# A change to a kernel

A Trainium2 kernel in raw Bass. Each change is traced through the code before it is run; then its result is given, and at the end why.

## The inputs

The reference program's inputs, by name, type and shape:

~~~text
x: float32 [8, 128, 512]
itok_B_0_7: int32 [8]
itok_B_0_2: int32 [8]
L0_cond_W: float32 [512, 512]
L0_cond_Wr: float32 [8, 512]
L0_cond_A: float32 [8, 16, 512]
L0_cond_B: float32 [8, 512, 16]
L0_attn_in_proj_w: float32 [18560, 512]
L0_attn_conv_w: float32 [10240, 1, 4]
L0_attn_conv_b: float32 [10240]
L0_attn_dt_bias: float32 [128]
L0_attn_A_log: float32 [128]
L0_attn_D: float32 [128]
L0_attn_norm_weight: float32 [8192]
L0_attn_out_proj_w: float32 [512, 8192]
L0_cond2_W: float32 [512, 512]
L0_cond2_lora_A: float32 [5, 512, 32]
L0_cond2_lora_B_w: float32 [512, 32]
L0_ffn_rmsnorm_weight: float32 [512]
L0_ffn_Wg: float32 [1376, 512]
L0_ffn_Wu: float32 [1376, 512]
L0_ffn_Wd: float32 [512, 1376]
~~~

## The kernel

This version passes the check below. Parts that the changes do not touch are left out, as marked.

~~~python
import concourse.bass as bass
from concourse import mybir
from contextlib import ExitStack
F32 = mybir.dt.float32
F32R = mybir.dt.float32r
BF16 = mybir.dt.bfloat16
I32 = mybir.dt.int32
ALU = mybir.AluOpType
ACT = mybir.ActivationFunctionType
AX = mybir.AxisListType
P = 128
NB, SEQ, DM = 8, 128, 512
TOK = NB * SEQ
HALF = TOK // 2
KT = DM // P
NH, HP = 128, 64
NG, NS = 8, 128
INTER = NH * HP
CT = INTER // P
GT = CT // NG
TAPS = 4
PAD = TAPS - 1
# ... lines 23 to 25 left out
NL, RL = 5, 32
FF = 1376
FT = (FF + P - 1) // P
FP = FT * P
FR = FF - (FT - 1) * P
GU = 4 * (NG - 2)
DT = DM // P
CHUNKS = [(0, 512), (512, 512), (1024, FF - 1024)]
QMAX = 127.0
ROUND = 12582912.0
ROUTE_DIFF = 15
DT_SP, DT_PARTS = 9, 15
COND_LOADS = 16 * 4
NORM_STEPS, H_STEPS = 6, 4
FFN_LOADS = 16 * 11
WQ = 4
BURSTS = {0: 0, 4: 1}
DVE_TURN = (1, 2, 5, 6)
def cut(start, size):
    return slice(start, start + size) if isinstance(start, int) else bass.ds(start, size)
def need(eng, sem, count):
    if isinstance(count, int) and count <= 0:
        return
    eng.wait_ge(sem, count)
def build(nc, x_tok, x_t, lang_ids, label_ids, cond_wt, cond_rt, cond_at, cond_bt, in_w, conv_w, conv_b,
          dt_bias, a_log, d_col, norm_col, out_wt, cond2_wt, lora_at, lora_bt, rms_w, w_gate_up, w_down, out):
    ctx = ExitStack()
    with ctx:
# ... lines 54 to 64 left out
        def sem(name):
            return ctx.enter_context(nc.semaphore(name))
# ... lines 67 to 75 left out
        ncol = sb("ncol", [P, CT], F32)
# ... lines 77 to 80 left out
        ws = sb("ws", [P, GU + DT], F32)
        wstat = sb("wstat", [P, 4], F32)
        at_gu = room(4 * DM)
        gu_raw = sb("gu_raw", [P, DM], F32, at_gu)
# ... lines 85 to 87 left out
        G = sb("G", [P, NG, NB, SEQ], F32)
# ... lines 89 to 99 left out
        wo_hi = sb("wo_hi", [P, GT // 2, DM], F32R)
        wo_lo = sb("wo_lo", [P, GT // 2, DM], F32R)
        wo_raw = [sb(f"wo_raw{i}", [P, DM], F32) for i in range(2)]
# ... lines 103 to 111 left out
        X = sb("X", [P, NB, P], F32)
        at_lm = room(8 * TOK)
        LM = sb("LM", [P, 2, TOK], F32, at_lm)
        at_sq = room(8 * TOK)
        wo_hi2 = sb("wo_hi2", [P, GT // 2, DM], F32R, at_lm)
        wo_lo2 = sb("wo_lo2", [P, GT // 2, DM], F32R, at_wraw)
# ... lines 118 to 138 left out
        au, ex, lg, u = (sb(n, [P, TOK], F32, at_xg + 4 * TOK * i) for i, n in enumerate(["au", "ex", "lg", "u"]))
        one_e, back, inv, zero = (sb(n, [P, TOK], F32, at_xg + 4 * TOK * (4 + i))
                                  for i, n in enumerate(["one_e", "back", "inv", "zero"]))
        sp = sb("sp", [P, TOK], F32, at_lm)
        xa = sb("xa", [P, TOK], F32, at_lm + 4 * TOK)
        parts = sb("parts", [P, 3, TOK], BF16, at_wo)
        hpar = sb("hpar", [P, 4], F32, at_s + 4 * NB * 14)
        wd_raw = sb("wd_raw", [P, FP], F32, at_xg)
# ... lines 147 to 170 left out
        low = fb("low", [P, RL], F32)
        lowt = fb("lowt", [RL, P], F32)
        sqx = fb("sqx", [P, DM], F32)
        fst = fb("fst", [P, 16], F32)
        xscale, hscale = fb("xscale", [P, NB], F32), fb("hscale", [P, NB], F32)
        x3 = fb("x3", [P, DM], F32)
# ... lines 177 to 179 left out
        us = fb("us", [P, FF], F32)
# ... lines 181 to 183 left out
        assert at_f[0] <= nc.sbuf_usable_end
        gu_dram = nc.dram_tensor("gu_dram", [P, GU, KT, P], BF16).ap()
        wd_dram = nc.dram_tensor("wd_dram", [P, FT, DM], BF16).ap()
        ws_dram = nc.dram_tensor("ws_dram", [GU + DT, P], F32).ap()
        seg_rows = nc.dram_tensor("seg_rows", [3, NH, TOK], BF16).ap()
        psA = ctx.enter_context(nc.psum_tensor("psA", [P, TOK], F32))
        psB = ctx.enter_context(nc.psum_tensor("psB", [P, TOK], F32))
        psC = ctx.enter_context(nc.psum_tensor("psC", [P, TOK], F32))
        psX = ctx.enter_context(nc.psum_tensor("psX", [P, HALF], F32))
        psO = ctx.enter_context(nc.psum_tensor("psO", [P, HALF], F32))
        conv_ps = [psA, psB]
        tail_ps = [psX[:]] + [ps[:, half * HALF:(half + 1) * HALF] for ps in (psA, psB, psC) for half in range(2)]
# ... lines 196 to 198 left out
        wo_loaded = [sem("wo_loaded0"), sem("wo_loaded1")]
# ... lines 200 to 206 left out
        dt_done, dt_act, dt_dve, dtT_done, dts_done = (sem("dt_done"), sem("dt_act"), sem("dt_dve"), sem("dtT_done"),
# ... lines 208 to 211 left out
        g_ready, g_done = sem("g_ready"), sem("g_done")
        seg_ready, scan_done, decay_done, lm_done = sem("seg_ready"), sem("scan_done"), sem("decay_done"), sem("lm_done")
# ... lines 214 to 220 stand in the diff
                                                    sem("wdt_done"))
        turned_stored = sem("turned_stored")
        gu_loaded, gu_steps, gut_ready, gut_done = (sem("gu_loaded"), sem("gu_steps"), sem("gut_ready"),
                                                    sem("gut_done"))
        wd_rounded, gu_rounded, norm_rounded = sem("wd_rounded"), sem("gu_rounded"), sem("norm_rounded")
# ... lines 226 to 229 left out
        norm_steps, q1t_ready, q1t_done = sem("norm_steps"), sem("q1t_ready"), sem("q1t_done")
        gu_ready, chunk_scaled, silu_done, prod_done = (sem("gu_ready"), sem("chunk_scaled"), sem("silu_done"),
                                                        sem("prod_done"))
        low_steps, h_steps, h_rounded, out_steps = sem("low_steps"), sem("h_steps"), sem("h_rounded"), sem("out_steps")
# ... lines 234 to 236 left out
        def _(sp_):
            def load_w(w, slot):
                need(sp_, w_lo_done, w - 1)
                sp_.dma_start(w_raw[slot][:], in_w[cut(w, 1)].rearrange("a p k c -> (a p) k c")).then_inc(w_loaded[slot], 16)
            def load_wo(v, slot):
                need(sp_, wo_lo_done, v - 1)
                sp_.dma_start(wo_raw[slot][:], out_wt[cut(v * P, P)]).then_inc(wo_loaded[slot], 16)
            def load_rows(g):
                need(sp_, rows_kept, g)
                for r in range(3):
                    sp_.dma_start(rows_next[2 * GT * r:2 * GT * (r + 1), :], seg_rows[r, cut(2 * GT * g, 2 * GT), :]
# ... lines 248 to 258 left out
            sp_.dma_start(hpar[:, 0:1], dt_bias.rearrange("(h a) -> h a", a=1)).then_inc(par_loaded, 16)
            sp_.dma_start(hpar[:, 1:2], a_log.rearrange("(h a) -> h a", a=1)).then_inc(par_loaded, 16)
# ... lines 261 to 263 left out
            sp_.dma_start(ncol[:], norm_col).then_inc(par_loaded, 16)
# ... lines 265 to 267 left out
            def wd_tile(m):
                sp_.dma_start(wd_raw[:], w_down[cut(m * P, P)]).then_inc(wd_loaded, 16)
            def wd_store(m):
                need(sp_, wdt_done, 2 * m + 2)
                sp_.dma_start(wd_dram[:, :, cut(m * P, P)], wd_t[:]).then_inc(turned_stored, 16)
            sp_.wait_ge(dt_dve, DT_PARTS)
            wd_tile(0)
            for r in range(3):
                sp_.dma_start(seg_rows[r], parts[:, r, :]).then_inc(seg_stored, 16)
# ... lines 277 to 289 left out
            def group(g, first, last):
                for c in range(GT):
# ... lines 292 to 296 left out
                    if not first and not last and c in DVE_TURN:
# ... lines 298 to 303 left out
                        sp_.dma_start(gu_raw[:], w_gate_up[cut(i * P, P)]).then_inc(gu_loaded, 16)
# ... lines 305 to 315 left out
                if last:
                    sp_.wait_ge(gu_steps, WQ * GU)
                    sp_.dma_start(ws_dram.rearrange("t p -> p t"), ws[:], allow_slow_non_contiguous=True).then_inc(ws_stored, 16)
# ... lines 319 to 324 left out
            sp_.wait_ge(lm_done, 4 * CT)
            sp_.wait_ge(gate_ready, CT)
            sp_.wait_ge(turned_stored, 16 * (DT + GU))
# ... lines 328 to 335 left out
            sp_.dma_start(wd_s[:], spread_of(flat[GU * P:GU * P + DM]).to_broadcast([P, DM])).then_inc(ffn_loaded, 16)
# ... lines 337 to 340 left out
            with sp_.Fori(0, NB) as t:
                sp_.wait_ge(out_steps, 2 * t + 2)
                sp_.dma_start(out[cut(t, 1)].rearrange("b s d -> (b s) d"),
                              acc[:, cut(t, 1), :].rearrange("p a d -> p (a d)")).then_inc(stored, 16)
            sp_.wait_ge(stored, 16 * NB)
        @block.gpsimd
        def _(pool):
# ... lines 348 to 359 left out
            def low_part(w, slot):
                need(pool, w_hi_done, w + 1)
                nc.gpsimd.tensor_tensor(w_lo[slot][:], w_raw[slot][:], w_hi[slot][:].bitcast(F32),
                                        ALU.subtract).then_inc(w_lo_done, 1)
            for w in range(4):
                low_part(w, w % 2)
# ... lines 366 to 374 stand in the diff
                        if tile == 0:
                            need(pool, ssq_ready, g)
                            nc.gpsimd.tensor_tensor(sqsum[:], xg[:, 0, :], xg[:, 0, :], ALU.mult).then_inc(sq_steps, 1)
                        else:
                            need(pool, sq_steps, base + 2 * tile - 1)
# ... lines 380 to 385 stand in the diff
                        nc.gpsimd.tensor_tensor(r_col[:, 2 * NB:3 * NB], r_col[:, 0:NB], r_col[:, NB:2 * NB],
                                                ALU.pow).then_inc(rms_done, 1)
# ... lines 388 to 390 left out
                        low_part(21 + 2 * n, 1)
            group(0, True, False)
# ... lines 393 to 398 stand in the diff
            with pool.Fori(0, NB) as t:
                root(t)
        @block.scalar
        def _(act):
            def split_w(slot, pair):
                need(act, w_loaded[slot], 16 * pair + 16)
                nc.scalar.activation(w_hi[slot][:], w_raw[slot][:], ACT.Copy).then_inc(w_hi_done, 1)
            def conv_in(q, i, ps, used):
                need(act, conv_ready, q + 1)
                need(act, conv_taps, PAD * (q + 1 - used))
                nc.scalar.activation(pre[i][:, :, PAD:PAD + SEQ], ps[:].rearrange("p (b l) -> p b l", b=NB),
                                     ACT.Copy).then_inc(conv_evac, 1)
                need(act, conv_done, q + 1 - used)
                nc.scalar.activation(cv[i][:], ps[:], ACT.Identity, bias=cb[:, cut(q, 1)],
                                     scale=cw[:, cut(q, 1), PAD]).then_inc(conv_evac, 1)
# ... lines 414 to 416 left out
            nc.scalar.activation(stat["e"][:], stat["diff"][:], ACT.Exp).then_inc(route_exp, 1)
            for half, ps in enumerate((psX, psO)):
                act.wait_ge(gt_done, half + 1)
                nc.scalar.activation(gts[:, half * HALF:(half + 1) * HALF], ps[:], ACT.Copy).then_inc(gt_copied, 1)
            for o, ps in enumerate((psB, psC, psA, psB)):
                act.wait_ge(h_done, o + 1)
                nc.scalar.activation(h_hi[:, o, :], ps[:], ACT.Copy).then_inc(h_hi_done, 1)
            act.wait_ge(par_loaded, 16 * 7)
            nc.scalar.activation(hpar[:, 2:3], hpar[:, 1:2], ACT.Exp).then_inc(dt_act, 1)
            act.wait_ge(dt_done, 1)
            nc.scalar.activation(au[:], psA[:], ACT.Abs, bias=hpar[:, 0:1]).then_inc(dt_act, 1)
            act.wait_ge(dt_act, 2)
            nc.scalar.activation(ex[:], au[:], ACT.Exp, scale=-1.0).then_inc(dt_act, 1)
            act.wait_ge(dt_act, 3)
            act.wait_ge(dve_consts, 2)
            nc.scalar.activation(lg[:], ex[:], ACT.Ln, bias=ones[:, 0:1]).then_inc(dt_act, 1)
            split_w(0, 1)
            def rounding(x, q, inv_, steps, first, rounded, at, part):
                if part == 0:
                    need(act, steps, first)
                    nc.scalar.activation(x, x, ACT.Copy, scale=inv_, bias=ROUND).then_inc(rounded, 1)
                else:
                    need(act, rounded, at + 1)
                    nc.scalar.activation(q, x, ACT.Copy, bias=-ROUND).then_inc(rounded, 1)
            def wd_round(m, part):
                if part and (not isinstance(m, int) or m):
                    need(act, wdt_ready, 2 * m)
                rounding(wd_raw[:], wd_q[:], wstat[:, 1:2], wd_steps, WQ * (m + 1), wd_rounded, 2 * m, part)
            def keep_rows(g):
                need(act, rows_loaded, 48 * (g + 1))
                need(act, seg_ready, 4 * GT * g)
                nc.scalar.activation(rows[:], rows_next[:], ACT.Copy).then_inc(rows_kept, 1)
            def bc_group(g, m=None, ahead=None):
                for i in range(2):
# ... lines 451 to 453 left out
                    if m is not None and i == 0:
# ... lines 455 to 462 left out
                bc_group(g)
            bc_group(3, 0)
# ... lines 465 to 483 stand in the diff
                need(act, xg_done, GT * gp + 4 + 4 * half)
                u_ = 2 * NB * gp + NB * half + t
                if t >= 2 or close:
                    need(act, o_ready, u_ - 1)
                nc.scalar.activation(xh[t % 2][:], xg[:, 4 * half:4 * half + 4, t * P:(t + 1) * P],
                                     ACT.Copy).then_inc(xh_done, 1)
            def group(g, first, last):
                for c in range(GT):
# ... lines 492 to 497 stand in the diff
                            split_w(0, 10 + n)
# ... lines 499 to 507 stand in the diff
                    if not last and c == GT - 1:
                        keep_rows(g + 1)
                    if burst is not None:
# ... lines 511 to 516 left out
                    if burst is not None:
                        xg_high(g - 1, burst, 3)
# ... lines 519 to 524 stand in the diff
                        gu_round(4 * (g - 1) + turn, 1)
                    if not last or 21 + 2 * n < NW:
                        split_w(1, 10 + n)
                    if burst is not None:
                        for t in range(4, NB):
                            xg_high(g - 1, burst, t)
                    if not first or c >= 4:
# ... lines 532 to 535 left out
            group(NG - 1, False, True)
            act.wait_ge(y_ready, CT)
# ... lines 538 to 543 stand in the diff
                nc.scalar.activation(x1s[:], acc[:, cut(t, 1), :].rearrange("p a d -> p (a d)"), ACT.Copy).then_inc(x1s_done, 1)
            def x_turned(t):
# ... lines 546 to 548 left out
                nc.scalar.activation(x1t[:].rearrange("p k c -> p (k c)"), psX[:], ACT.Copy).then_inc(x1t_done, 1)
            def low_turned(t):
                need(act, lowt_ready, t + 1)
                nc.scalar.activation(lowt[:], psO[0:RL, 256:256 + P], ACT.Copy, scale=0.5).then_inc(lowt_done, 1)
            def mean_squared(t):
                need(act, x2_ready, t + 1)
                nc.scalar.activation(sqx[:], psC[:, 0:DM], ACT.Square, accum_out=fst[:, 0:1]).then_inc(ssqf_done, 1)
            def norm_round(t):
                for part in range(2):
                    rounding(x3[:], q1[:], fst[:, 4:5], norm_steps, NORM_STEPS * (t + 1), norm_rounded, 2 * t, part)
            def ffn(t):
# ... lines 560 to 564 left out
                for i, (a, m) in enumerate(CHUNKS):
# ... lines 566 to 569 left out
                for part in range(2):
                    rounding(us[:], q2[:, 0:FF], fst[:, 7:8], h_steps, H_STEPS * (t + 1), h_rounded, 2 * t, part)
                    if adapt:
                        (low_turned, mean_squared)[part](t + 2)
# ... lines 574 to 590 left out
        def _(dve):
# ... lines 592 to 597 left out
            V.tensor_tensor(pick[:], ident[0:48, 0:16], ident[0:48, 16:32], ALU.add).then_inc(dve_consts, 1)
# ... lines 599 to 602 left out
            V.tensor_tensor(pick[:], pick[:], ident[0:48, 32:48], ALU.add).then_inc(dve_consts, 1)
            V.tensor_copy(ident_b[:], ident[:]).then_inc(dve_consts, 1)
            count = [0]
            def step(ins):
                count[0] += 1
                ins.then_inc(route, 1)
                dve.wait_ge(route, count[0])
# ... lines 610 to 616 left out
            step(V.scalar_tensor_tensor(S["logit"][:], S["eq"][:], 5.0,
                                        psX[:, 0:NB * NE].rearrange("p (b e) -> p b e", b=NB), ALU.mult, ALU.add))
            def best(src, mx, key, one):
                step(V.tensor_reduce(T[mx][:], src[:], AX.X, ALU.max))
                step(V.tensor_tensor(S["eq"][:], src[:], wide(T[mx][:]), ALU.is_equal))
                step(V.tensor_tensor(S["key"][:], S["eq"][:], over(down[:]), ALU.mult))
                step(V.tensor_reduce(T[key][:], S["key"][:], AX.X, ALU.max))
                step(V.tensor_tensor(S[one][:], S["key"][:], wide(T[key][:]), ALU.is_equal))
            best(S["logit"], "max1", "key1", "one1")
            step(V.scalar_tensor_tensor(S["rest"][:], S["one1"][:], -3e38, S["logit"][:], ALU.mult, ALU.add))
            best(S["rest"], "max2", "key2", "one2")
            step(V.tensor_tensor(T["diff"][:], T["max2"][:], T["max1"][:], ALU.subtract))
            assert count[0] == ROUTE_DIFF
            dve.wait_ge(route_exp, 1)
            step(V.tensor_scalar(T["den"][:], T["e"][:], 1.0, None, ALU.add))
            step(V.reciprocal(T["w1"][:], T["den"][:]))
            step(V.tensor_tensor(T["w2"][:], T["e"][:], T["w1"][:], ALU.mult))
            step(V.tensor_scalar(T["w1"][:], T["w1"][:], 2.0, None, ALU.mult))
            step(V.tensor_scalar(T["w2"][:], T["w2"][:], 2.0, None, ALU.mult))
            step(V.tensor_tensor(S["gate1"][:], S["one1"][:], wide(T["w1"][:]), ALU.mult))
            step(V.tensor_tensor(S["gate2"][:], S["one2"][:], wide(T["w2"][:]), ALU.mult))
            step(V.tensor_tensor(S["gate1"][:], S["gate1"][:], S["gate2"][:], ALU.add))
# ... lines 639 to 642 left out
            for half in range(2):
                dve.wait_ge(gt_copied, half + 1)
                V.tensor_tensor(Hg[:, half * HALF:(half + 1) * HALF], psA[:, half * HALF:(half + 1) * HALF],
                                gts[:, half * HALF:(half + 1) * HALF], ALU.mult).then_inc(hg_done, 1)
# ... lines 647 to 692 stand in the diff
                    need(dve, conv_taps, PAD * q + PAD - 1 - k)
                out_ = cv[i][:].rearrange("p (b l) -> p b l", b=NB)
                V.scalar_tensor_tensor(out_, pre[i][:, :, k:k + SEQ], cw[:, cut(q, 1), k], out_, ALU.mult,
                                       ALU.add).then_inc(conv_taps, 1)
            def mask_g(g):
                need(dve, g_ready, g + 1)
                V.tensor_tensor(G[:, cut(g, 1), :, :].rearrange("p a b l -> p (a b) l"),
                                psC[:].rearrange("p (b l) -> p b l", b=NB),
                                keep_ge[:].unsqueeze(1).to_broadcast([P, NB, SEQ]), ALU.mult).then_inc(g_done, 1)
# ... lines 702 to 708 stand in the diff
                    V.tensor_copy(dts[:, 4 * half:4 * half + 4, :], ps[:].rearrange("p (b h) -> p b h", b=4)).then_inc(dts_done, 1)
            def bc_group(g, between=None):
                for i in range(2):
                    for k in (2, 1, 0):
                        tap(2 * g + i, i, k)
# ... lines 714 to 726 stand in the diff
                    if i == 0:
                        need(dve, turned_stored, 16 * m)
# ... lines 729 to 740 left out
            for lab in range(NL):
                last = V.tensor_scalar(label_sel[:, :, lab], lab_f[:], float(lab), None, ALU.is_equal)
# ... lines 743 to 749 left out
            def finish(m, tile):
                need(dve, y_ready, m + 1)
                V.scalar_tensor_tensor(hs[tile % 2][:], hs[tile % 2][:], dcol[:, cut(m, 1)], psC[:], ALU.mult,
                                       ALU.add).then_inc(y_done, 1)
                need(dve, y_done, m + 1)
                need(dve, gate_done, m + 1)
                V.tensor_tensor(xg[:, tile, :], hs[tile % 2][:], gate[:], ALU.mult).then_inc(xg_done, 1)
            def scan(n, k):
                need(dve, seg_ready, 4 * n + k + 1)
                need(dve, y_ready, n)
                V.tensor_tensor_scan(LM[:, k // 2, (k % 2) * HALF:(k % 2 + 1) * HALF], psX[:], keep_gt[:], 0.0,
                                     ALU.add, ALU.mult).then_inc(scan_done, 1)
            def xg_low(gp, half, t):
                u_ = 2 * NB * gp + NB * half + t
                need(dve, xh_done, u_ + 1)
                V.tensor_tensor(xl[t % 2][:], xg[:, 4 * half:4 * half + 4, t * P:(t + 1) * P],
                                xh[t % 2][:].bitcast(F32), ALU.subtract).then_inc(xl_done, 1)
            def add_out(gp, half, t, ps):
                u_ = 2 * NB * gp + NB * half + t
                need(dve, rms_done, gp + 1)
# ... lines 770 to 779 stand in the diff
            def drain_burst(gp, half):
                for t in range(NB):
# ... lines 782 to 784 left out
            def group(g, first, last):
                for c in range(GT):
                    n = GT * g + c
                    tail = last and c == GT - 1
                    burst = None if first else BURSTS.get(c)
# ... lines 790 to 831 stand in the diff
                    if burst == 0:
                        variance(g - 1)
                    if burst is not None:
                        drain_burst(g - 1, burst)
            group(0, True, False)
# ... lines 837 to 851 stand in the diff
                add_out(NG - 1, u_ // NB, u_ % NB, tail_ps[u_ % len(tail_ps)])
                if u_ < NB:
# ... lines 854 to 858 left out
            def low_part(t):
                need(dve, lowf_ready, t + 1)
                V.tensor_tensor(lowm[:], psO[:, 0:NL * RL].rearrange("p (a r) -> p a r", a=NL),
                                label_sel[:, cut(t, 1), :].rearrange("p a l -> p (a l)").unsqueeze(2).to_broadcast([P, NL, RL]),
                                ALU.mult).then_inc(low_steps, 1)
                dve.wait_ge(low_steps, 2 * t + 1)
                V.tensor_reduce(low[:], lowm[:].rearrange("p a r -> p r a"), AX.X, ALU.add).then_inc(low_steps, 1)
            def mean_square(t):
                need(dve, ssqf_done, t + 1)
                V.tensor_scalar(fst[:, 1:2], fst[:, 0:1], 1.0 / DM, 1e-6, ALU.mult, ALU.add).then_inc(norm_steps, 1)
# ... lines 869 to 876 stand in the diff
            def h_turned(t):
                for i, (ps, a, b) in enumerate(((psX, 0, 8), (psO, 8, FT))):
                    need(dve, q2t_ready, 2 * t + i + 1)
                    clipped(q2t[:, a:b, :].rearrange("p b c -> p (b c)"), ps).then_inc(q2t_done, 1)
            def finish_tile(t):
                need(dve, down_ready, t + 1)
                V.scalar_tensor_tensor(of[:], psC[:, DM:2 * DM], hscale[:, cut(t, 1)], wd_s[:], ALU.mult, ALU.mult
                                       ).then_inc(out_steps, 1)
                need(dve, out_steps, 2 * t + 1)
                tile = acc[:, cut(t, 1), :].rearrange("p a d -> p (a d)")
                V.tensor_tensor(tile, tile, of[:], ALU.add).then_inc(out_steps, 1)
            def ffn(t):
# ... lines 889 to 895 left out
                for i, (a, m) in enumerate(CHUNKS):
                    need(dve, gu_ready, 6 * t + 2 * i + 1)
                    lo = (i % 2) * HALF
                    V.scalar_tensor_tensor(gs[:, a:a + m], psA[:, lo:lo + m], xscale[:, cut(t, 1)], gu_s[:, a:a + m],
                                           ALU.mult, ALU.mult).then_inc(chunk_scaled, 1)
                    need(dve, gu_ready, 6 * t + 2 * i + 2)
                    V.scalar_tensor_tensor(us[:, a:a + m], psB[:, lo:lo + m], xscale[:, cut(t, 1)],
                                           gu_s[:, FF + a:FF + a + m], ALU.mult, ALU.mult).then_inc(chunk_scaled, 1)
                if down_:
                    h_turned(t - 1)
                for i, (a, m) in enumerate(CHUNKS):
                    need(dve, silu_done, 3 * t + i + 1)
# ... lines 908 to 914 stand in the diff
                    low_part(t + 2)
                if down_:
# ... lines 917 to 930 left out
        def _(pe):
            M = nc.tensor.matmul
            def half_of(ps, half):
                return ps[:, half * HALF:(half + 1) * HALF]
# ... lines 935 to 942 left out
            for half in range(2):
                for k in range(KT):
                    last = M(half_of(psA, half), cat_[:, k, :], half_of(xT[:, k, :], half), start=k == 0, stop=k == KT - 1)
# ... lines 946 to 967 left out
            base(2, psA)
            lora(2, psA)
# ... lines 970 to 973 left out
            def project(w, slot, ps, ready, between=None):
                need(pe, w_lo_done, w + 1)
                for half in range(2):
                    for k in range(KT):
                        M(half_of(ps, half), w_hi[slot][:, k, :], half_of(h_hi[:, k, :], half), start=k == 0, stop=False)
                        M(half_of(ps, half), w_hi[slot][:, k, :], half_of(h_lo[:, k, :], half), start=False, stop=False)
                        last = M(half_of(ps, half), w_lo[slot][:, k, :], half_of(h_hi[:, k, :], half), start=False,
                                 stop=k == KT - 1)
                    if half == 0 and between:
                        between()
                last.then_inc(ready, 1)
            project(0, 0, psA, dt_done)
            pe.wait_ge(dt_act, 2)
            pe.wait_ge(dt_dve, 1)
# ... lines 988 to 996 left out
            def bc_group(g, between=None):
# ... lines 998 to 1005 stand in the diff
                need(pe, wdt_done, 2 * m)
                for i, (ps, a, b) in enumerate(((psX, 0, 8), (psO, 8, FT))):
# ... lines 1008 to 1019 left out
            def turn_dt():
                pe.wait_ge(dt_dve, DT_SP)
                pe.wait_ge(wdt_done, 2 * DT)
                for b in range(NB):
                    ps = (psX, psO)[b // 4]
                    last = nc.tensor.transpose(ps[:, (b % 4) * P:(b % 4 + 1) * P], sp[:, b * SEQ:(b + 1) * SEQ], ident[:])
# ... lines 1026 to 1029 left out
            project(17, 1, psA, conv_ready)
# ... lines 1031 to 1053 left out
            def last_tiles(half):
                need(pe, wo_lo_done, GT * (NG - 1) + 4 * half + 4)
                for t in range(NB):
# ... lines 1057 to 1068 left out
                    high, low = ((wo_hi, wo_lo), (wo_hi2, wo_lo2))[half]
# ... lines 1070 to 1154 left out
            def adapt_low(t):
                need(pe, low_steps, 2 * t + 2)
                nc.tensor.transpose(psO[0:RL, 256:256 + P], low[:], ident[:]).then_inc(lowt_ready, 1)
# ... lines 1158 to 1266 left out
~~~

## The check

Each version is built for the chip and then run in the instruction-level simulator with its race detector on. The run must end, and the outputs must be finite and agree with the reference within bounds. A version can fail by a data race, a semaphore race, a deadlock, NaN or inf, wrong values, a read of memory that it has not written, or a refusal by the build. The simulator fills memory that was never written with NaN and refuses most reads of bytes that still belong to an earlier tile. The race detector takes semaphore waits and drains, with what follows from them, as order. Queue order serves between TensorE's matmuls and transposes, except in the row-tile case below; on another engine it does not order a compute instruction's write after an earlier compute instruction's read, whatever the distance. It also counts as data races, when nothing orders them, two engines on one PSUM bank and 32-partition quadrant, reads included; two matmuls from different row tiles of one tiling mode into one bank and quadrant; and two Pool instructions in which different Q7 cores both read or both write the same 16 partitions, the cores being counted from each operand's start partition. A wait on an engine's compute instruction covers its earlier compute instructions. Most reads of SBUF or PSUM bytes last written under another tensor's name are refused, padding included.

## Change 1, to the kernel above

~~~diff
--- before.py
+++ after.py
@@ -214,7 +214,7 @@
         xt_ready, x_done, gate_ready, gate_done = sem("xt_ready"), sem("x_done"), sem("gate_ready"), sem("gate_done")
         y_ready, y_done, xg_done, sq_steps = sem("y_ready"), sem("y_done"), sem("xg_done"), sem("sq_steps")
         ssq_ready, var_done, rms_done = sem("ssq_ready"), sem("var_done"), sem("rms_done")
-        wo_hi_done, wo_lo_done = sem("wo_hi_done"), sem("wo_lo_done")
+        wo_scaled, wo_hi_done, wo_lo_done = sem("wo_scaled"), sem("wo_hi_done"), sem("wo_lo_done")
         xh_done, xl_done, o_ready, acc_done = sem("xh_done"), sem("xl_done"), sem("o_ready"), sem("acc_done")
         stored = sem("stored")
         wd_loaded, wd_steps, wdt_ready, wdt_done = (sem("wd_loaded"), sem("wd_steps"), sem("wdt_ready"),
@@ -366,9 +366,15 @@
             with pool.Fori(2, 10) as i:
                 low_part(2 * i, 0)
                 low_part(2 * i + 1, 1)
+            def out_low(v, i, high=wo_hi, low=wo_lo):
+                need(pool, wo_hi_done, v + 1)
+                nc.gpsimd.tensor_tensor(low[:, i, :], wo_raw[i % 2][:], high[:, i, :].bitcast(F32),
+                                        ALU.subtract).then_inc(wo_lo_done, 1)
             def group(g, first, last):
                 for c in range(GT + (1 if last else 0)):
                     n = GT * g + c
+                    if not first or c >= 5:
+                        out_low(n - 5, (c - 1) % 4)
                     if not (first and c == 0):
                         tile, base = (c - 1) % GT, (2 * GT - 1) * (g if c else g - 1)
                         need(pool, xg_done, n)
@@ -380,6 +386,9 @@
                             nc.gpsimd.tensor_tensor(sq[:], xg[:, tile, :], xg[:, tile, :], ALU.mult).then_inc(sq_steps, 1)
                             need(pool, sq_steps, base + 2 * tile)
                             nc.gpsimd.tensor_tensor(sqsum[:], sqsum[:], sq[:], ALU.add).then_inc(sq_steps, 1)
+                    if c == GT:
+                        pool.wait_ge(gate_ready, CT)
+                        out_low(CT - 4, 0, wo_hi2, wo_lo2)
                     if not first and c == 0 or c == GT:
                         gp = g if c == 0 else g + 1
                         need(pool, var_done, gp)
@@ -393,6 +402,8 @@
             with pool.Fori(1, NG - 1) as g:
                 group(g, False, False)
             group(NG - 1, False, True)
+            for i in range(1, 4):
+                out_low(CT - 4 + i, i, wo_hi2, wo_lo2)
             def root(t):
                 need(pool, norm_steps, NORM_STEPS * t + 1)
                 nc.gpsimd.tensor_tensor(fst[:, 2:3], fst[:, 1:2], r_col[:, NB:NB + 1], ALU.pow).then_inc(rmsf_done, 1)
@@ -465,19 +476,24 @@
             with act.Fori(4, DT + 3) as g:
                 bc_group(g, g - 3)
             def scan_ahead():
+                keep_rows(0)
                 conv_in(2 * NG, 0, psA, 2)
                 split_w(1, 9)
-                keep_rows(0)
             bc_group(DT + 3, ahead=scan_ahead)
             act.wait_ge(conv_taps, PAD * (2 * NG + 1))
             act.wait_ge(g_ready, NG)
             nc.scalar.activation(hs[0][:], cv[0][:], ACT.Silu).then_inc(conv_done, 1)
+            def out_scaled(v, slot):
+                need(act, wo_loaded[slot], 8 * (v - slot) + 16)
+                nc.scalar.activation(wo_raw[slot][:], wo_raw[slot][:], ACT.Copy, scale=ncol[:, cut(v, 1)]).then_inc(wo_scaled, 1)
             def out_high(v, slot, i, to=wo_hi):
-                need(act, wo_loaded[slot], 8 * (v - slot) + 16)
+                need(act, wo_scaled, v + 1)
                 if to is wo_hi:
                     need(act, o_ready, 2 * (v - i))
-                nc.scalar.activation(to[:, i, :], wo_raw[slot][:], ACT.Identity,
-                                     scale=ncol[:, cut(v, 1)]).then_inc(wo_hi_done, 1)
+                nc.scalar.activation(to[:, i, :], wo_raw[slot][:], ACT.Copy).then_inc(wo_hi_done, 1)
+            def decay(n, j):
+                need(act, scan_done, 4 * n + 2 * j + 2)
+                nc.scalar.activation(LM[:, j, :], LM[:, j, :], ACT.Exp).then_inc(decay_done, 1)
             def gu_round(i, part):
                 rounding(gu_raw[:], gu_q[:], wstat[:, 1:2], gu_steps, WQ * (i + 1), gu_rounded, 2 * i, part)
             def xg_high(gp, half, t, close=False):
@@ -492,6 +508,7 @@
                     n = GT * g + c
                     tail = last and c == GT - 1
                     burst = None if first else BURSTS.get(c)
+                    decay(n, 0)
                     if not tail:
                         conv_in(2 * NG + 1 + n, 0, psA, 1)
                         if not last or 20 + 2 * n < NW:
@@ -499,9 +516,7 @@
                     if burst is not None:
                         xg_high(g - 1, burst, 0)
                         xg_high(g - 1, burst, 1)
-                    for j in range(2):
-                        need(act, scan_done, 4 * n + 2 * j + 2)
-                        nc.scalar.activation(LM[:, j, :], LM[:, j, :], ACT.Exp).then_inc(decay_done, 1)
+                    decay(n, 1)
                     turn = DVE_TURN.index(c) if not first and not last and c in DVE_TURN else None
                     if turn is not None:
                         gu_round(4 * (g - 1) + turn, 0)
@@ -519,6 +534,8 @@
                     need(act, gate_ready, n + 1)
                     need(act, xg_done, n)
                     nc.scalar.activation(gate[:], psB[:], ACT.Silu).then_inc(gate_done, 1)
+                    if not first or c >= 4:
+                        out_scaled(n - 4, c % 2)
                     if turn is not None:
                         if turn:
                             need(act, gut_ready, 4 * (g - 1) + turn)
@@ -538,6 +555,8 @@
             for half in range(2):
                 for t in range(NB):
                     xg_high(NG - 1, half, t, close=True)
+                    if half == 0 and 1 <= t < 5:
+                        out_scaled(CT - 5 + t, (t - 1) % 2)
                     if half == 0 and 2 <= t < 6:
                         out_high(CT - 6 + t, t % 2, t - 2, wo_hi2)
             def copy_x(t):
@@ -647,46 +666,58 @@
             for o, ps in enumerate((psB, psC, psA, psB)):
                 dve.wait_ge(h_hi_done, o + 1)
                 V.tensor_tensor(h_lo[:, o, :], ps[:], h_hi[:, o, :].bitcast(F32), ALU.subtract).then_inc(h_lo_done, 1)
-            def scales(x, stats, scale, steps, first, kept=None, after=False):
+            def scales(x, stats, scale, kept, steps, first, part=None, after=False):
                 big, inv_ = stats
-                todo = [lambda: V.tensor_reduce(big, x, AX.X, ALU.max, apply_absolute_value=True),
-                        lambda: V.tensor_scalar(scale, big, 1.0 / QMAX, 1e-8, ALU.mult, ALU.max)]
-                if kept is not None:
-                    todo += [lambda: V.tensor_copy(kept, scale)]
-                todo += [lambda: V.reciprocal(inv_, scale)]
-                for i, make in enumerate(todo):
-                    if i or after:
-                        need(dve, steps, first + i)
-                    make().then_inc(steps, 1)
+                if part in (None, 0):
+                    if after:
+                        need(dve, steps, first)
+                    V.tensor_reduce(big, x, AX.X, ALU.max, apply_absolute_value=True).then_inc(steps, 1)
+                if part in (None, 1):
+                    need(dve, steps, first + 1)
+                    V.tensor_scalar(scale, big, 1.0 / QMAX, 1e-8, ALU.mult, ALU.max).then_inc(steps, 1)
+                if part in (None, 2):
+                    need(dve, steps, first + 2)
+                    V.tensor_copy(kept, scale).then_inc(steps, 1)
+                if part in (None, 3):
+                    need(dve, steps, first + 3)
+                    V.reciprocal(inv_, scale).then_inc(steps, 1)
             def clipped(to, ps):
                 return V.tensor_scalar(to, ps[:].bitcast(BF16)[:, 0:to.shape[-1]], QMAX, -QMAX, ALU.min, ALU.max)
-            dt_chain = [
-                lambda: V.tensor_scalar(u[:], psA[:], hpar[:, 0:1], 0.0, ALU.add, ALU.max),
-                lambda: V.tensor_scalar(one_e[:], ex[:], 1.0, None, ALU.add),
-                lambda: V.tensor_scalar(back[:], one_e[:], -1.0, 1e-30, ALU.add, ALU.max),
-                lambda: V.reciprocal(inv[:], back[:]),
-                lambda: V.tensor_tensor(inv[:], inv[:], ex[:], ALU.mult),
-                lambda: V.scalar_tensor_tensor(zero[:], one_e[:], 1.0, ex[:], ALU.is_equal, ALU.mult),
-                lambda: V.tensor_tensor(inv[:], inv[:], lg[:], ALU.mult),
-                lambda: V.tensor_tensor(zero[:], zero[:], u[:], ALU.add),
-                lambda: V.tensor_tensor(sp[:], zero[:], inv[:], ALU.add),
-                lambda: V.tensor_scalar(hpar[:, 3:4], hpar[:, 2:3], -1.0, None, ALU.mult),
-                lambda: V.tensor_scalar(xa[:], sp[:], hpar[:, 3:4], None, ALU.mult),
-                lambda: V.tensor_copy(parts[:, 0, :], xa[:]),
-                lambda: V.tensor_tensor(xa[:], xa[:], parts[:, 0, :], ALU.subtract),
-                lambda: V.tensor_copy(parts[:, 1, :], xa[:]),
-                lambda: V.tensor_tensor(parts[:, 2, :], xa[:], parts[:, 1, :], ALU.subtract)]
-            assert len(dt_chain) == DT_PARTS
-            def dt_steps(a, b):
-                for i in range(a, b):
-                    if i:
-                        dve.wait_ge(dt_dve, i)
-                    dt_chain[i]().then_inc(dt_dve, 1)
+            def after_dt(count):
+                dve.wait_ge(dt_dve, count)
+            def dt_product():
+                after_dt(4)
+                V.tensor_tensor(inv[:], inv[:], ex[:], ALU.mult).then_inc(dt_dve, 1)
+                after_dt(5)
+                V.scalar_tensor_tensor(zero[:], one_e[:], 1.0, ex[:], ALU.is_equal, ALU.mult).then_inc(dt_dve, 1)
+                V.tensor_tensor(inv[:], inv[:], lg[:], ALU.mult).then_inc(dt_dve, 1)
+            def dt_sum():
+                after_dt(7)
+                V.tensor_tensor(zero[:], zero[:], u[:], ALU.add).then_inc(dt_dve, 1)
+                after_dt(8)
+                V.tensor_tensor(sp[:], zero[:], inv[:], ALU.add).then_inc(dt_dve, 1)
+                V.tensor_scalar(hpar[:, 3:4], hpar[:, 2:3], -1.0, None, ALU.mult).then_inc(dt_dve, 1)
+            def dt_first_part():
+                after_dt(10)
+                V.tensor_scalar(xa[:], sp[:], hpar[:, 3:4], None, ALU.mult).then_inc(dt_dve, 1)
+                after_dt(11)
+                V.tensor_copy(parts[:, 0, :], xa[:]).then_inc(dt_dve, 1)
+                after_dt(12)
+                V.tensor_tensor(xa[:], xa[:], parts[:, 0, :], ALU.subtract).then_inc(dt_dve, 1)
+            def dt_other_parts():
+                after_dt(13)
+                V.tensor_copy(parts[:, 1, :], xa[:]).then_inc(dt_dve, 1)
+                after_dt(14)
+                V.tensor_tensor(parts[:, 2, :], xa[:], parts[:, 1, :], ALU.subtract).then_inc(dt_dve, 1)
             dve.wait_ge(par_loaded, 16 * 7)
             dve.wait_ge(dt_act, 2)
-            dt_steps(0, 1)
+            V.tensor_scalar(u[:], psA[:], hpar[:, 0:1], 0.0, ALU.add, ALU.max).then_inc(dt_dve, 1)
             dve.wait_ge(dt_act, 4)
-            dt_steps(1, 4)
+            V.tensor_scalar(one_e[:], ex[:], 1.0, None, ALU.add).then_inc(dt_dve, 1)
+            after_dt(2)
+            V.tensor_scalar(back[:], one_e[:], -1.0, 1e-30, ALU.add, ALU.max).then_inc(dt_dve, 1)
+            after_dt(3)
+            V.reciprocal(inv[:], back[:]).then_inc(dt_dve, 1)
             def tap(q, i, k):
                 need(dve, conv_evac, 2 * q + 2)
                 if k < PAD - 1:
@@ -702,7 +733,7 @@
             for i in range(2):
                 for k in (2, 1, 0):
                     tap(i, i, k)
-                dt_steps(4 + 3 * i, 7 + 3 * i)
+                (dt_product, dt_sum)[i]()
             def dt_turned():
                 for half, ps in enumerate((psX, psO)):
                     dve.wait_ge(dtT_done, half + 1)
@@ -714,13 +745,12 @@
                     if i == 0 and between:
                         between()
                     if isinstance(g, int) and g == 1:
-                        dt_steps(10 + 3 * i, 13 + 3 * i if i == 0 else DT_PARTS)
+                        (dt_first_part, dt_other_parts)[i]()
                 mask_g(g - 1)
             def wd_scales(m):
                 dve.wait_ge(wd_loaded, 16 * (m + 1))
                 need(dve, wd_rounded, 2 * m)
-                scales(wd_raw[:], (wstat[:, 0:1], wstat[:, 1:2]), wstat[:, 2:3], wd_steps, WQ * m,
-                         ws[:, cut(GU + m, 1)])
+                scales(wd_raw[:], (wstat[:, 0:1], wstat[:, 1:2]), wstat[:, 2:3], ws[:, cut(GU + m, 1)], wd_steps, WQ * m)
             def wd_turned(m):
                 for i, (ps, a, b) in enumerate(((psX, 0, 8), (psO, 8, FT))):
                     need(dve, wdt_ready, 2 * m + i + 1)
@@ -770,10 +800,13 @@
                 need(dve, o_ready, u_ + 1)
                 V.scalar_tensor_tensor(acc[:, t, :], ps, r_col[:, 2 * NB + t:2 * NB + t + 1], acc[:, t, :],
                                        ALU.mult, ALU.add).then_inc(acc_done, 1)
-            def out_low(v, i, high=wo_hi, low=wo_lo):
-                need(dve, wo_hi_done, v + 1)
-                V.scalar_tensor_tensor(low[:, i, :], wo_raw[i % 2][:], ncol[:, cut(v, 1)], high[:, i, :].bitcast(F32),
-                                       ALU.mult, ALU.subtract).then_inc(wo_lo_done, 1)
+            def decay_times_g(n, c, k):
+                need(dve, decay_done, 2 * n + k // 2 + 1)
+                part = LM[:, k // 2, (k % 2) * HALF:(k % 2 + 1) * HALF]
+                V.tensor_tensor(part, part, G[:, (2 * c + k // 2) % NG, 4 * (k % 2):4 * (k % 2) + 4, :]
+                                .rearrange("p b l -> p (b l)"), ALU.mult).then_inc(lm_done, 1)
+            def gu_scales(i, part):
+                scales(gu_raw[:], (wstat[:, 0:1], wstat[:, 1:2]), wstat[:, 2:3], ws[:, cut(i, 1)], gu_steps, WQ * i, part)
             def variance(gp):
                 need(dve, ssq_ready, gp + 1)
                 V.tensor_scalar(r_col[:, 0:NB], psO[:, 0:NB], 1.0 / (GT * P), 1e-5, ALU.mult, ALU.add).then_inc(var_done, 1)
@@ -790,42 +823,45 @@
                     scan(n, 0)
                     if not (first and c == 0):
                         finish(n - 1, (c - 1) % GT)
-                    if not first or c >= 5:
-                        out_low(n - 5, (c - 1) % 4)
                     scan(n, 1)
                     scan(n, 2)
                     if first and c == 0:
                         mask_g(NG - 1)
+                    decay_times_g(n, c, 0)
                     need(dve, xt_ready, n + 1)
                     V.tensor_tensor(X[:].rearrange("p b (j c) -> p b j c", j=2),
                                     psC[:].rearrange("p (b j c) -> p b j c", b=NB, j=2),
                                     dts[:, :, cut(2 * n, 2)].unsqueeze(3).to_broadcast([P, NB, 2, HP]),
                                     ALU.mult).then_inc(x_done, 1)
                     scan(n, 3)
+                    decay_times_g(n, c, 1)
                     if not first and not last and c - 1 in DVE_TURN:
                         i = 4 * (g - 1) + DVE_TURN.index(c - 1)
                         need(dve, gut_ready, i + 1)
                         need(dve, turned_stored, 16 * (DT + i))
                         clipped(gu_t[:].rearrange("p k c -> p (k c)"), psO).then_inc(gut_done, 1)
+                    turn = None
                     if not first and not last and c in DVE_TURN:
                         k = DVE_TURN.index(c)
-                        i = 4 * (g - 1) + k
-                        need(dve, gu_loaded, 16 * (i + 1))
+                        turn = 4 * (g - 1) + k
+                        need(dve, gu_loaded, 16 * (turn + 1))
                         if k:
-                            need(dve, gu_rounded, 2 * i)
-                        scales(gu_raw[:], (wstat[:, 0:1], wstat[:, 1:2]), wstat[:, 2:3],
-                               gu_steps, WQ * i, ws[:, cut(i, 1)])
+                            need(dve, gu_rounded, 2 * turn)
+                        gu_scales(turn, 0)
                     if burst is not None:
                         xg_low(g - 1, burst, 0)
                         xg_low(g - 1, burst, 1)
                     q = 2 * NG + 1 + n
                     if not tail:
                         tap(q, 0, 2)
-                    for k in range(4):
-                        need(dve, decay_done, 2 * n + k // 2 + 1)
-                        part = LM[:, k // 2, (k % 2) * HALF:(k % 2 + 1) * HALF]
-                        V.tensor_tensor(part, part, G[:, (2 * c + k // 2) % NG, 4 * (k % 2):4 * (k % 2) + 4, :]
-                                        .rearrange("p b l -> p (b l)"), ALU.mult).then_inc(lm_done, 1)
+                    if turn is not None:
+                        gu_scales(turn, 1)
+                    decay_times_g(n, c, 2)
+                    if turn is not None:
+                        gu_scales(turn, 2)
+                    decay_times_g(n, c, 3)
+                    if turn is not None:
+                        gu_scales(turn, 3)
                     if not tail:
                         tap(q, 0, 1)
                         tap(q, 0, 0)
@@ -837,15 +873,11 @@
             with dve.Fori(1, NG - 1) as g:
                 group(g, False, False)
             group(NG - 1, False, True)
-            out_low(CT - 5, 3)
             xg_low(NG - 1, 0, 0)
             xg_low(NG - 1, 0, 1)
             finish(CT - 1, GT - 1)
-            dve.wait_ge(gate_ready, CT)
             for t in range(2, NB):
                 xg_low(NG - 1, 0, t)
-                if t < 6:
-                    out_low(CT - 6 + t, t - 2, wo_hi2, wo_lo2)
                 if t == 6:
                     variance(NG - 1)
             for u_ in range(2 * NB):
@@ -869,8 +901,8 @@
             def normed(t):
                 need(dve, rmsf_done, t + 1)
                 V.scalar_tensor_tensor(x3[:], psC[:, 0:DM], fst[:, 2:3], rms_s[:], ALU.mult, ALU.mult).then_inc(norm_steps, 1)
-                scales(x3[:], (fst[:, 3:4], fst[:, 4:5]), fst[:, 5:6], norm_steps, NORM_STEPS * t + 2,
-                       xscale[:, cut(t, 1)], after=True)
+                scales(x3[:], (fst[:, 3:4], fst[:, 4:5]), fst[:, 5:6], xscale[:, cut(t, 1)], norm_steps,
+                       NORM_STEPS * t + 2, after=True)
             def norm_turned(t):
                 need(dve, q1t_ready, t + 1)
                 clipped(q1t[:].rearrange("p k c -> p (k c)"), psX).then_inc(q1t_done, 1)
@@ -908,7 +940,7 @@
                     need(dve, chunk_scaled, 6 * t + 2 * i + 2)
                     V.tensor_tensor(us[:, a:a + m], us[:, a:a + m], gs[:, a:a + m], ALU.mult).then_inc(prod_done, 1)
                 need(dve, prod_done, 3 * t + 3)
-                scales(us[:], (fst[:, 6:7], fst[:, 7:8]), fst[:, 8:9], h_steps, H_STEPS * t, hscale[:, cut(t, 1)])
+                scales(us[:], (fst[:, 6:7], fst[:, 7:8]), fst[:, 8:9], hscale[:, cut(t, 1)], h_steps, H_STEPS * t)
                 if norm:
                     norm_turned(t + 1)
                 if adapt:
@@ -998,8 +1030,8 @@
                 for i in range(2):
                     need(pe, conv_evac, 4 * g + 2 * i - 2)
                     project(2 * g + 1 + i, (1 + i) % 2, conv_ps[i], conv_ready)
-                    if i == 0 and between:
-                        between()
+                if between:
+                    between()
                 gram(g - 1)
             def turn_wd(m):
                 need(pe, wd_rounded, 2 * m + 2)
~~~

### Trace

1. The hunks in order.
 - Semaphore `wo_scaled` is added.
 - Pool gains `out_low` (`wo_raw`, `wo_hi`, `wo_lo`, `wo_hi2`, `wo_lo2`), called per c, once at `c == GT`, and three times after the last group.
 - Activation: `keep_rows(0)` moves up; `out_scaled` multiplies `wo_raw` by `ncol` in place; `out_high` becomes a plain copy; `decay(n, 0)` moves before `conv_in`; the closing loop gains four `out_scaled`.
 - Vector: `scales` is split into parts, `dt_chain` becomes four functions, `out_low` and its `gate_ready` wait go, and `decay_times_g` is spread out and interleaved with `gu_scales`.
 - TensorE: `between()` moves behind both projections of `bc_group`.

2. dt chain count: 4 single steps, then 3 + 3 + 3 + 2 = 15 = `DT_PARTS`. `sp` is the ninth increment, matching `DT_SP` = 9. Is any operand read before its write is waited for? `inv*lg` follows `after_dt(5)`, and `inv*ex` is increment 5. `xa` follows `after_dt(10)`; its in-place subtraction follows 12; `parts[2]` follows 14. All are covered.

3. `scales` parts: each waits `first + 1`, `+ 2`, `+ 3`, the increments of the part before. `gu_scales(turn, 0..3)` makes 4 = `WQ` increments per tile, and `gu_round` waits `WQ * (i + 1)`. Activation reaches `gu_round` after `decay(n, 1)`, which needs `scan_done` 4n+4. Vector issues `scan(n, 3)` before any of that turn's scales, and `decay_times_g(n, c, 2)` needs only `decay_done` 2n+2. No cycle here.

4. Decay order. At n = 0, `decay(0, 0)` waits `scan_done` 2. Vector issues scan 0, 1, 2 and then `decay_times_g(0, 0, 0)`, which waits `decay_done` 1. At n = 20 the values are 82 and 41. `scan(n, 0)` needs `y_ready` n before LM is overwritten. `lm_done` still gets 4 per n.

5. `between()` on TensorE: Vector's `between` after the i = 0 taps now waits for a transpose behind the second projection. That projection needs `conv_evac` 4g, met by the conv tiles up to 2g-1, and `w_lo_done` for its weight. The Activation lines that place the weight split in `bc_group` are left out, so this is not settled either way.

6. Pool `out_low` in the steady state. First trip: group 0, c = 5, gives v = 0, i = 0, `wo_raw[0]`. Middle: n = 8g, c = 0, gives v = 8g-5, i = (-1)%4 = 3, slot 1; 8g-5 is 3 mod 4 and odd. Last: c = 8 of group 7, n = 64, gives v = 59, i = 3. Indices agree. The operands are all SBUF, legal for Pool.

7. Does anything order its write of `wo_lo[:, i]` after TensorE's earlier reads? It waits `wo_hi_done` v+1, and `out_high` waits `o_ready` 2*(v-i) before that increment. For v = 8, i = 0 this is 16, both bursts of group 0. Is scaling in place safe against the load and the copy? `out_scaled` waits `wo_loaded`, `out_high` waits `wo_scaled` v+1, and the next load waits `wo_lo_done`. Closed.

8. Timing of a steady trip: burst 1 at c = 4 of group g uses v up to 8g-1, and Pool makes that `out_low` at n = 8g+4 before its `xg_done` wait. `out_scaled(n - 4)` needs that tile's load, which needs `wo_lo_done` n-5, so `out_low(n - 6)`, at Pool's trip n-1. No cycle.

9. `wo_lo2` lies over the weight region. Pool's `pool.wait_ge(gate_ready, CT)` comes before `out_low(60, ...)`, so the last projection has completed, and the later three follow it on Pool. That access is ordered.

10. Now the closing section, Pool's side. At c = 8 of the last group: `out_low(59, 3)`; `xg_done` 64; squares; `gate_ready` 64; `out_low(60, 0, wo_hi2, wo_lo2)`; then, since `c == GT`, gp = 7 + 1 = 8 and `need(pool, var_done, gp)`. Only after the group ends come `out_low` 61, 62, 63. So while Pool stands at `var_done` 8, `wo_lo_done` is at most 61.

11. Activation's side, half 0.
 - t = 0: `xg_high`.
 - t = 1: `xg_high`, `out_scaled(60, 0)`; load 60 needs `wo_lo_done` 59, available.
 - t = 2: `xg_high`, `out_scaled(61, 1)`; load 61 needs 60, given by `out_low(59)`. Then `out_high(60, ...)`, so `wo_hi_done` is 61 and Pool can make `out_low(60)`.
 - t = 3: `out_scaled(62, 0)`; load 62 needs 61, given by `out_low(60)`. Then `out_high(61, ...)`.
 - t = 4: `xg_high`, then `out_scaled(63, 1)`, which needs `wo_loaded[1]` at 8*62 + 16 = 512. Slot 1 takes the odd tiles 1 to 63, 32 loads of 16, so 512 includes tile 63.

12. Can tile 63 be loaded? `load_wo` has `need(sp_, wo_lo_done, v - 1)`, that is 62, which includes `out_low(61)`. By step 10 that instruction stands behind `var_done` 8 on Pool.

13. Who gives `var_done` 8? Vector's `variance` runs for gp = 0 to 6 in groups 1 to 7, then `if t == 6: variance(NG - 1)`. It follows `xg_low(NG - 1, 0, t)` for t up to 6. With u_ = 112 + 6 = 118, that needs `xh_done` 119, given only by Activation's `xg_high` at t = 6.

14. Activation's t = 6 stands behind t = 4's `out_scaled(63, 1)` on its in-order queue. The cycle is closed: Activation waits for load 63; the load waits for `out_low(61)`; Pool waits for `var_done` 8 before it; Vector waits for `xh_done` 119; Activation has given 117 (t = 0 to 4). Does a left-out line break it? The limit of 62 is the printed line of `load_wo`, whatever its call site, and `var_done` is raised only in `variance`. Before the change Vector itself made `out_low(61)` at t = 3, ahead of the variance, so no such cycle existed.

15. Weighing: the steady-state accesses close on their waits, the riskiest being `wo_lo2`, held by `gate_ready`. The cycle of step 14 depends on no timing and is met on every schedule once the last group ends. Step 5 stays open on left-out lines, but a fault there would be a hang as well. The forecast is that the run stops with all the engines waiting in the closing section.

Verdict before the run: it deadlocks (chance of passing: 3 in 100).

### Result

The version deadlocked.

~~~text
DeadlockException: Deadlock detected!
simulate(): machine quiescent with 50 timeline(s) still parked — deadlock:
  core 0 I-1139: parked on SemWait { wait: SyncWait { sync_type: semaphore, id: 154, ant_name: Some("var_done"), wait_mode: sem_ge_imm, wait_value: Some(8), wait_reg: None }, receive_overhead_ns: 35 }
  core 0 I-2429: parked on SemWait { wait: SyncWait { sync_type: semaphore, id: 111, ant_name: Some("wo_loaded1"), wait_mode: sem_ge_imm, wait_value: Some(512), wait_reg: None }, receive_overhead_ns: 8 }
  core 0 I-4620: parked on SemWait { wait: SyncWait { sync_type: semaphore, id: 159, ant_name: Some("xh_done"), wait_mode: sem_ge_imm, wait_value: Some(118), wait_reg: None }, receive_overhead_ns: 7 }
[cut]
~~~

## Trying a fix

Steps 10 to 14 found it: Pool parks on `var_done` 8 before `out_low` 61, Activation on `wo_loaded1` 512. Vector's `xh_done` 118 is its t = 5 wait, just ahead of the 119 named. The repair must put `out_low` 61 to 63 before Pool's `var_done` wait.

~~~diff
--- before.py
+++ after.py
@@ -389,5 +389,6 @@
                     if c == GT:
                         pool.wait_ge(gate_ready, CT)
-                        out_low(CT - 4, 0, wo_hi2, wo_lo2)
+                        for i in range(4):
+                            out_low(CT - 4 + i, i, wo_hi2, wo_lo2)
                     if not first and c == 0 or c == GT:
                         gp = g if c == 0 else g + 1
@@ -403,6 +404,4 @@
                 group(g, False, False)
             group(NG - 1, False, True)
-            for i in range(1, 4):
-                out_low(CT - 4 + i, i, wo_hi2, wo_lo2)
             def root(t):
                 need(pool, norm_steps, NORM_STEPS * t + 1)
~~~

Pool now waits for `wo_hi_done` 64 before `var_done` 8. Activation gives that at t = 5, after `xh_done` 118 and `o_ready` 116. Four closing products fit in the seven `tail_ps` tiles, so they likely need no `add_out` and no `rms_done` 8. The squares still precede the waits, and `wo_lo_done` still ends at 64. The remaining risk is a left-out TensorE wait or a fault hidden behind the deadlock, which weighs little. Chance of passing: 87 in 100.

The patched version passed the check.

The pass confirms the ring and its cure; the patched version was not run on a chip. "The repair must put `out_low` 61 to 63" is too strong: load 63 needs `wo_lo_done` 62, so 61 alone was owed. Tiles 62 and 63 also precede the `pow`, though `var_done` 8 already follows `wo_hi_done` 64 on Activation's queue. That the closing products need no `add_out` was a guess at left-out lines.

## Why change 1 failed

The deciding rule comes from the code: a wait cannot be met by work queued behind an engine whose progress depends on that wait. Before the change Vector issued `out_low` for tile 61 at t = 3, ahead of its own `variance(NG - 1)` at t = 6, so the load never stood behind the variance. A chip would hang too (not run), because the waits are the program's own.

The trace in hindsight. The forecast of the trace was right. Steps 10 to 13 decided it. One detail of step 14 is false: "Vector waits for `xh_done` 119". Vector parks one pass earlier, at t = 5, on 112 + 5 + 1 = 118; 119 is what the t = 6 pass would need, and the ring is the same. Step 5 rested on left-out lines. Its doubt about the moved `between()` is settled for the check, since the patched version keeps that hunk and runs through.

To carry over. When work moves to another engine's queue, check the last trips: list what each load and wait needs from that queue, and whether the needed instruction now stands behind a wait that depends on it.
